# First version of a fused kernel: WKV cross-attention with layernorms, and a 4-bit feed-forward with LoRA folded into the weights, hand-synchronised over five engines

A Trainium2 kernel in raw Bass, reviewed for correctness before it was run.

## The reference

~~~python
import numpy as np
import jax
import jax.numpy as jnp
def _softmax(x, axis=-1):
    return jax.nn.softmax(x, axis=axis)
def _gelu(x):
    return jax.nn.gelu(x, approximate=True)
def _silu(x):
    return jax.nn.silu(x)
def _sigmoid(x):
    return jax.nn.sigmoid(x)
def _layernorm(x, axis=-1, eps=1e-05):
    m = jnp.mean(x, axis=axis, keepdims=True)
    v = jnp.var(x, axis=axis, keepdims=True)
    return (x - m) / jnp.sqrt(v + eps)
def _scatter_add(tgt, idx, src, axis=0):
    return tgt.at[idx].add(src)
def _segment_sum(src, seg, n):
    return jax.ops.segment_sum(src, seg, n)
kernel_name = 'mk_xattn_ffn_d1_seqx_r4_bcf1e5'
def setup_inputs(seed: int=0):
    np.random.seed(seed)
    _w = jnp.asarray
    def _rec_inputs():
        import jax
        import jax.numpy as jnp
        _rk = jax.random.key(seed)
        x = 0.000341 + 1 * jax.random.normal(jax.random.fold_in(_rk, 1), (16, 256, 512), jnp.float32)
        _lenS = 256 - jax.random.randint(jax.random.fold_in(_rk, 7), (16,), 0, max(1, 256 // 4) + 1, jnp.int32)
        _lenS2 = 256 - jax.random.randint(jax.random.fold_in(_rk, 8), (16,), 0, max(1, 256 // 4) + 1, jnp.int32)
        _ctx_2048P = jax.random.normal(jax.random.fold_in(_rk, 11), (16, 16, 512), jnp.float32)
        _ctx_2048c = jax.random.dirichlet(jax.random.fold_in(_rk, 511), 0.3 * jnp.ones((16,), jnp.float32), (16, 256))
        _ctx_2048t = jnp.einsum('bsk,bkd->bsd', _ctx_2048c, _ctx_2048P)
        _ctx_2048t = _ctx_2048t * jax.lax.rsqrt(jnp.mean(jnp.square(_ctx_2048t)) + 1e-12) * 0.953939
        ctx_2048 = -1.47943e-05 + 1.00017 * (_ctx_2048t + 0.3 * jax.random.normal(jax.random.fold_in(_rk, 611), (16, 256, 512), jnp.float32))
        return (x, ctx_2048)
    x, ctx_2048 = _rec_inputs()
    def _L0_xattn_setup():
        import jax, jax.numpy as jnp
        import numpy as np
        def _wkv(time_decay, time_first, k, v):
            w = -jnp.exp(time_decay)
            u = time_first
            B, T, C = k.shape
            aa = jnp.zeros((B, C), dtype=k.dtype)
            bb = jnp.zeros((B, C), dtype=k.dtype)
            pp = jnp.full((B, C), -1e+38, dtype=k.dtype)
            def step(carry, kv_t):
                aa, bb, pp = carry
                kt, vt = kv_t
                ww = u + kt
                q = jnp.maximum(pp, ww)
                e1 = jnp.exp(pp - q)
                e2 = jnp.exp(ww - q)
                y_t = (e1 * aa + e2 * vt) / (e1 * bb + e2)
                ww2 = pp + w
                q2 = jnp.maximum(ww2, kt)
                e1b = jnp.exp(ww2 - q2)
                e2b = jnp.exp(kt - q2)
                new_carry = (e1b * aa + e2b * vt, e1b * bb + e2b, q2)
                return (new_carry, y_t)
            ks = jnp.transpose(k, (1, 0, 2))
            vs = jnp.transpose(v, (1, 0, 2))
            _, ys = jax.lax.scan(step, (aa, bb, pp), (ks, vs))
            return jnp.transpose(ys, (1, 0, 2))
        key = jax.random.key(seed)
        k1, k2, k3, k4 = jax.random.split(key, 4)
        B, T, C = (8, 256, 512)
        return {'batch_size': B, 'seq_len': T, 'embedding_dim': C, 'time_decay': jax.random.normal(k1, (C,), dtype=jnp.float32), 'time_first': jax.random.normal(k2, (C,), dtype=jnp.float32), 'k': jax.random.normal(k3, (B, T, C), dtype=jnp.float32), 'v': jax.random.normal(k4, (B, T, C), dtype=jnp.float32)}
    _L0_xattn_all = _L0_xattn_setup()
    _L0_xattn_in = {k: v for k, v in _L0_xattn_all.items() if k in ('time_decay', 'time_first')}
    del _L0_xattn_all
    def _L0_ffn_setup():
        import jax, jax.numpy as jnp
        import numpy as np
        BLOCK = 64
        def dequant4bit(q, scale):
            return (q.astype(jnp.float32) - 7.5) * jnp.repeat(scale, BLOCK, axis=1)
        key = jax.random.key(seed)
        ks = jax.random.split(key, 11)
        B, S, D, H, R = (4, 512, 512, 2048, 16)
        return {'x1': jax.random.normal(ks[0], (B, S, D), jnp.float32), 'w_up_q': jax.random.randint(ks[1], (H, D), 0, 16, dtype=jnp.int32), 'w_up_scale': jax.random.uniform(ks[2], (H, D // BLOCK), jnp.float32) * 0.02, 'b_up': jax.random.normal(ks[3], (H,), jnp.float32) * 0.01, 'w_up_lora_a': jax.random.normal(ks[4], (D, R), jnp.float32) * 0.02, 'w_up_lora_b': jax.random.normal(ks[5], (R, H), jnp.float32) * 0.02, 'w_down_q': jax.random.randint(ks[6], (D, H), 0, 16, dtype=jnp.int32), 'w_down_scale': jax.random.uniform(ks[7], (D, H // BLOCK), jnp.float32) * 0.02, 'b_down': jax.random.normal(ks[8], (D,), jnp.float32) * 0.01, 'w_down_lora_a': jax.random.normal(ks[9], (H, R), jnp.float32) * 0.02, 'w_down_lora_b': jax.random.normal(ks[10], (R, D), jnp.float32) * 0.02}
    _L0_ffn_all = _L0_ffn_setup()
    _L0_ffn_in = {k: v for k, v in _L0_ffn_all.items() if k in ('w_up_q', 'w_up_scale', 'b_up', 'w_up_lora_a', 'w_up_lora_b', 'w_down_q', 'w_down_scale', 'b_down', 'w_down_lora_a', 'w_down_lora_b')}
    del _L0_ffn_all
    return {'x': x, 'ctx_2048': ctx_2048, 'L0_xattn_time_decay': _L0_xattn_in['time_decay'], 'L0_xattn_time_first': _L0_xattn_in['time_first'], 'L0_ffn_w_up_q': _L0_ffn_in['w_up_q'], 'L0_ffn_w_up_scale': _L0_ffn_in['w_up_scale'], 'L0_ffn_b_up': _L0_ffn_in['b_up'], 'L0_ffn_w_up_lora_a': _L0_ffn_in['w_up_lora_a'], 'L0_ffn_w_up_lora_b': _L0_ffn_in['w_up_lora_b'], 'L0_ffn_w_down_q': _L0_ffn_in['w_down_q'], 'L0_ffn_w_down_scale': _L0_ffn_in['w_down_scale'], 'L0_ffn_b_down': _L0_ffn_in['b_down'], 'L0_ffn_w_down_lora_a': _L0_ffn_in['w_down_lora_a'], 'L0_ffn_w_down_lora_b': _L0_ffn_in['w_down_lora_b']}
def reference(x, ctx_2048, L0_xattn_time_decay, L0_xattn_time_first, L0_ffn_w_up_q, L0_ffn_w_up_scale, L0_ffn_b_up, L0_ffn_w_up_lora_a, L0_ffn_w_up_lora_b, L0_ffn_w_down_q, L0_ffn_w_down_scale, L0_ffn_b_down, L0_ffn_w_down_lora_a, L0_ffn_w_down_lora_b):
    import jax
    import jax.numpy as jnp
    def _L0_xattn_ref(batch_size, seq_len, embedding_dim, time_decay, time_first, k, v):
        import jax, jax.numpy as jnp
        import numpy as np
        def _wkv(time_decay, time_first, k, v):
            w = -jnp.exp(time_decay)
            u = time_first
            B, T, C = k.shape
            aa = jnp.zeros((B, C), dtype=k.dtype)
            bb = jnp.zeros((B, C), dtype=k.dtype)
            pp = jnp.full((B, C), -1e+38, dtype=k.dtype)
            def step(carry, kv_t):
                aa, bb, pp = carry
                kt, vt = kv_t
                ww = u + kt
                q = jnp.maximum(pp, ww)
                e1 = jnp.exp(pp - q)
                e2 = jnp.exp(ww - q)
                y_t = (e1 * aa + e2 * vt) / (e1 * bb + e2)
                ww2 = pp + w
                q2 = jnp.maximum(ww2, kt)
                e1b = jnp.exp(ww2 - q2)
                e2b = jnp.exp(kt - q2)
                new_carry = (e1b * aa + e2b * vt, e1b * bb + e2b, q2)
                return (new_carry, y_t)
            ks = jnp.transpose(k, (1, 0, 2))
            vs = jnp.transpose(v, (1, 0, 2))
            _, ys = jax.lax.scan(step, (aa, bb, pp), (ks, vs))
            return jnp.transpose(ys, (1, 0, 2))
        assert seq_len <= 256
        return _wkv(time_decay, time_first, k, v)
    def _L0_ffn_ref(x1, w_up_q, w_up_scale, b_up, w_up_lora_a, w_up_lora_b, w_down_q, w_down_scale, b_down, w_down_lora_a, w_down_lora_b):
        import jax, jax.numpy as jnp
        import numpy as np
        BLOCK = 64
        def dequant4bit(q, scale):
            return (q.astype(jnp.float32) - 7.5) * jnp.repeat(scale, BLOCK, axis=1)
        w_up = dequant4bit(w_up_q, w_up_scale).T
        y1 = x1 @ w_up + b_up + x1 @ w_up_lora_a @ w_up_lora_b
        x2 = jax.nn.relu(y1)
        w_down = dequant4bit(w_down_q, w_down_scale).T
        y2 = x2 @ w_down + b_down + x2 @ w_down_lora_a @ w_down_lora_b
        return y2
    x = x + _L0_xattn_ref(16, 256, 512, L0_xattn_time_decay, L0_xattn_time_first, _layernorm(x, axis=-1), ctx_2048)
    x = x + _L0_ffn_ref(_layernorm(x, axis=-1), L0_ffn_w_up_q, L0_ffn_w_up_scale, L0_ffn_b_up, L0_ffn_w_up_lora_a, L0_ffn_w_up_lora_b, L0_ffn_w_down_q, L0_ffn_w_down_scale, L0_ffn_b_down, L0_ffn_w_down_lora_a, L0_ffn_w_down_lora_b)
    return x
_drawn_inputs = setup_inputs
def setup_inputs(seed=0):
    import zlib
    import numpy as np
    out = dict(_drawn_inputs(seed))
    spreads = {}
    factors = {'L0_ffn_b_up': 8.0, 'L0_ffn_b_down': 8.0}
    for name, (base, spread) in spreads.items():
        noise = np.random.default_rng([zlib.crc32(name.encode()), seed]).standard_normal(out[name].shape)
        drawn = base * np.exp(spread * noise) if base else spread * noise
        out[name] = jnp.asarray(drawn.astype(out[name].dtype))
    for name, factor in factors.items():
        out[name] = (out[name] * factor).astype(out[name].dtype)
    return out
~~~

## The kernel

A first version; none has passed the check yet.

The kernel processes two sequences (512 tokens) per trip. It runs the WKV recurrence as hardware scans in channel-major layout and the feed-forward as float32r matmuls on high and low halves, so that near-fp32 accuracy is kept. A prologue dequantises the weights, transposes them on TensorE, adds the LoRA product in PSUM and splits the sums into resident high and low parts, while the first pair's attention runs in between. After that, attention for pair p+1 is interleaved with the feed-forward of pair p, with semaphores alone ordering the engines.

~~~python
from contextlib import ExitStack
import concourse.bass as bass
from concourse import mybir
F32 = mybir.dt.float32
F32R = mybir.dt.float32r
I32 = mybir.dt.int32
ALU = mybir.AluOpType
ACT = mybir.ActivationFunctionType
P = 128
BATCH = 16
SEQ = 256
D = 512
HID = 2048
RANK = 16
BLOCK = 64
ZERO = 7.5
EPS = 1e-5
PAIR = 2 * SEQ
NPAIR = BATCH * SEQ // PAIR
KT = D // P
HT = HID // P
JT = PAIR // P
NB = D // BLOCK
DB = KT * (P // BLOCK)
LORA_DN = 32
BN = 6
def build(nc, x, ctx_t, decay, first, q_up, s_up, b_up, lora_rows, lora_cols, q_dn, s_dn, b_dn, out):
    xt = x.rearrange("(n j p) d -> n j p d", p=P, j=JT)
    ot = out.rearrange("(n j p) d -> n j p d", p=P, j=JT)
    vt = ctx_t.rearrange("(c p) (n t) -> n c p t", p=P, t=PAIR)
    with ExitStack() as ctx:
        def sb(name, shape, dt=F32):
            return ctx.enter_context(nc.sbuf_tensor(name, shape, dt))
        def psum(name):
            return ctx.enter_context(nc.psum_tensor(name, [P, 512], F32))
        def sem(name):
            return ctx.enter_context(nc.semaphore(name))
        up_hi = sb("up_hi", [P, KT, HID], F32R)
        up_lo = sb("up_lo", [P, KT, HID], F32R)
        dn_hi = sb("dn_hi", [P, HT, D], F32R)
        dn_lo = sb("dn_lo", [P, HT, D], F32R)
        wq_up = sb("wq_up", [P, 2, D])
        wq_dn = sb("wq_dn", [P, 2, D])
        sc_up = sb("sc_up", [P, HT, NB])
        sc_dn = sb("sc_dn", [P, HT, DB])
        lo_rows = sb("lo_rows", [LORA_DN + RANK, D])
        lo_cols = sb("lo_cols", [LORA_DN + RANK, 2, P])
        bias_up = sb("bias_up", [P, HT])
        bias_dn = sb("bias_dn", [P, D])
        ident = sb("ident", [P, P])
        par = sb("par", [P, 2, KT])
        base = sb("base", [P, KT])
        half = sb("half", [P, JT])
        expo = sb("expo", [P, 3, KT])
        omega = sb("omega", [P, KT])
        alpha = sb("alpha", [P, KT])
        beta = sb("beta", [P, KT])
        xin = sb("xin", [P, JT, D])
        mix = sb("mix", [P, JT, D])
        res = sb("res", [P, JT, D])
        st1 = sb("st1", [P, JT, BN])
        st2 = sb("st2", [P, JT, BN])
        mv1 = sb("mv1", [P, JT, 2])
        mv2 = sb("mv2", [P, JT, 2])
        var1 = sb("var1", [P, JT])
        var2 = sb("var2", [P, JT])
        rstd1 = sb("rstd1", [P, JT])
        rstd2 = sb("rstd2", [P, JT])
        neg1 = sb("neg1", [P, JT])
        shift1 = sb("shift1", [P, JT])
        vin = sb("vin", [P, 2, PAIR])
        ea = sb("ea", [P, PAIR])
        kv = sb("kv", [P, PAIR])
        kva = sb("kva", [P, PAIR])
        past = sb("past", [P, PAIR])
        den = sb("den", [P, PAIR])
        n_hi = sb("n_hi", [P, KT, PAIR], F32R)
        n_lo = sb("n_lo", [P, KT, PAIR], F32R)
        relu = sb("relu", [P, PAIR])
        h_hi = sb("h_hi", [P, 2, PAIR], F32R)
        h_lo = sb("h_lo", [P, 2, PAIR], F32R)
        turn = [psum("turn0"), psum("turn1")]
        y1 = [psum("y1_0"), psum("y1_1")]
        acc = [psum(f"acc{t}") for t in range(JT)]
        par_in = sem("par_in")
        scale_in = sem("scale_in")
        lora_in = sem("lora_in")
        bias_up_in = sem("bias_up_in")
        bias_dn_in = sem("bias_dn_in")
        qup_in = [sem(f"qup_in{s}") for s in range(2)]
        qdn_in = [sem(f"qdn_in{s}") for s in range(2)]
        col_in = [sem(f"col_in{s}") for s in range(2)]
        x_mix = [sem(f"x_mix{j}") for j in range(JT)]
        x_in = [sem(f"x_in{j}") for j in range(JT)]
        v_in = [sem(f"v_in{s}") for s in range(2)]
        stored = [sem(f"stored{j}") for j in range(JT)]
        const_set = sem("const_set")
        id_zero = sem("id_zero")
        id_done = sem("id_done")
        par_step = sem("par_step")
        par_done = sem("par_done")
        deq_done = sem("deq_done")
        wt_done = sem("wt_done")
        whi_done = sem("whi_done")
        wlo_done = sem("wlo_done")
        bn1_done = sem("bn1_done")
        mv1_done = sem("mv1_done")
        ln1_step = sem("ln1_step")
        ln1_done = sem("ln1_done")
        e_done = sem("e_done")
        et_done = sem("et_done")
        ea_done = sem("ea_done")
        kv_done = sem("kv_done")
        kva_done = sem("kva_done")
        pastb_done = sem("pastb_done")
        den_done = sem("den_done")
        rec_done = sem("rec_done")
        pasta_done = sem("pasta_done")
        num_done = sem("num_done")
        wkv_done = sem("wkv_done")
        yt_done = sem("yt_done")
        x1_done = sem("x1_done")
        bn2_done = sem("bn2_done")
        mv2_done = sem("mv2_done")
        ln2_step = sem("ln2_step")
        ln2_done = sem("ln2_done")
        n_done = sem("n_done")
        nt_done = sem("nt_done")
        nhi_done = sem("nhi_done")
        nlo_done = sem("nlo_done")
        up_done = sem("up_done")
        relu_done = sem("relu_done")
        hhi_done = sem("hhi_done")
        hlo_done = sem("hlo_done")
        down_done = sem("down_done")
        acc_done = sem("acc_done")
        res_done = sem("res_done")
        out_done = sem("out_done")
        block = ctx.enter_context(nc.Block())
        @block.sync
        def _(sp):
            def load_weights(i):
                if i >= 2:
                    sp.wait_ge(wt_done, 2 * (i - 1))
                sp.dma_start(wq_up[:, i % 2, :].bitcast(I32), q_up[i]).then_inc(qup_in[i % 2], 16)
                sp.dma_start(wq_dn[:, i % 2, :].bitcast(I32), q_dn[i]).then_inc(qdn_in[i % 2], 16)
                sp.dma_start(lo_cols[:, i % 2, :], lora_cols[i]).then_inc(col_in[i % 2], 16)
            def load_mix(q, j):
                sp.dma_start(mix[:, j, :], xt[q, j]).then_inc(x_mix[j], 16)
            def load_x(q, j):
                sp.dma_start(xin[:, j, :], xt[q, j]).then_inc(x_in[j], 16)
            def load_v(q, c):
                sp.dma_start(vin[:, c % 2, :], vt[q, c]).then_inc(v_in[c % 2], 16)
            for j in range(JT):
                load_mix(0, j)
            sp.dma_start(par[:, 0, :], decay).then_inc(par_in, 16)
            sp.dma_start(par[:, 1, :], first).then_inc(par_in, 16)
            load_v(0, 0)
            load_v(0, 1)
            sp.dma_start(sc_up[:], s_up).then_inc(scale_in, 16)
            sp.dma_start(sc_dn[:], s_dn).then_inc(scale_in, 16)
            sp.dma_start(lo_rows[:], lora_rows).then_inc(lora_in, 16)
            load_weights(0)
            load_weights(1)
            sp.dma_start(bias_up[:], b_up).then_inc(bias_up_in, 16)
            sp.dma_start(bias_dn[:], b_dn.broadcast_to([P, D])).then_inc(bias_dn_in, 16)
            for j in range(JT):
                load_x(0, j)
            for i in range(2, HT):
                load_weights(i)
                if i in (4, 6):
                    c = 2 + (i - 4) // 2
                    sp.wait_ge(kv_done, c - 1)
                    load_v(0, c)
            def pair(p, is_first, is_last):
                if not is_last:
                    q = p + 1
                    sp.wait_ge(nt_done, KT * q)
                    for j in range(JT):
                        load_mix(q, j)
                    sp.wait_ge(kv_done, KT * q)
                    load_v(q, 0)
                    load_v(q, 1)
                if not is_first:
                    for j in range(JT):
                        sp.wait_ge(out_done, JT * p - JT + j + 1)
                        sp.dma_start(ot[p - 1, j], res[:, j, :]).then_inc(stored[j], 16)
                if not is_last:
                    for j in range(JT):
                        sp.wait_ge(res_done, JT * p + j + 1)
                        load_x(q, j)
                    for c in range(2, KT):
                        sp.wait_ge(kv_done, KT * q + c - 1)
                        load_v(q, c)
            pair(0, True, False)
            with sp.Fori(1, NPAIR - 1) as p:
                pair(p, False, False)
            pair(NPAIR - 1, False, True)
            for j in range(JT):
                sp.wait_ge(out_done, JT * (NPAIR - 1) + j + 1)
                sp.dma_start(ot[NPAIR - 1, j], res[:, j, :]).then_inc(stored[j], 16)
            for j in range(JT):
                sp.wait_ge(stored[j], 16 * NPAIR)
        @block.gpsimd
        def _(pool):
            nc.gpsimd.memset(ident[:], 0.0).then_inc(id_zero, 1)
            nc.gpsimd.memset(base[:], 2.718281828459045).then_inc(const_set, 1)
            nc.gpsimd.memset(half[:], -0.5).then_inc(const_set, 1)
            pool.wait_ge(id_zero, 1)
            nc.gpsimd.affine_select(out=ident[:], in_=ident[:], compare_op=ALU.not_equal, fill=1.0, base=0,
                                    pattern=[[-1, P]], channel_multiplier=1).then_inc(id_done, 1)
            pool.wait_ge(par_in, 32)
            pool.wait_ge(const_set, 2)
            nc.gpsimd.tensor_tensor(expo[:, 0, :], base[:], par[:, 0, :], ALU.pow).then_inc(par_step, 1)
            nc.gpsimd.tensor_scalar(expo[:, 1, :], par[:, 1, :], 0.0, -1.0, ALU.max, ALU.mult).then_inc(par_step, 1)
            nc.gpsimd.tensor_scalar(expo[:, 2, :], par[:, 1, :], 0.0, None, ALU.min).then_inc(par_step, 1)
            pool.wait_ge(par_step, 3)
            nc.gpsimd.tensor_scalar(expo[:, 0, :], expo[:, 0, :], -1.0, None, ALU.mult).then_inc(par_step, 1)
            nc.gpsimd.tensor_tensor(alpha[:], base[:], expo[:, 1, :], ALU.pow).then_inc(par_done, 1)
            nc.gpsimd.tensor_tensor(beta[:], base[:], expo[:, 2, :], ALU.pow).then_inc(par_done, 1)
            pool.wait_ge(par_step, 4)
            nc.gpsimd.tensor_tensor(omega[:], base[:], expo[:, 0, :], ALU.pow).then_inc(par_done, 1)
            def ln1(q):
                pool.wait_ge(mv1_done, JT * q + JT)
                nc.gpsimd.tensor_scalar(var1[:], mv1[:, :, 1], EPS, None, ALU.add).then_inc(ln1_step, 1)
                nc.gpsimd.tensor_scalar(neg1[:], mv1[:, :, 0], -1.0, None, ALU.mult).then_inc(ln1_step, 1)
                pool.wait_ge(ln1_step, 3 * q + 2)
                nc.gpsimd.tensor_tensor(rstd1[:], var1[:], half[:], ALU.pow).then_inc(ln1_step, 1)
                pool.wait_ge(ln1_step, 3 * q + 3)
                nc.gpsimd.tensor_tensor(shift1[:], neg1[:], rstd1[:], ALU.mult).then_inc(ln1_done, 1)
            def ln2(q):
                pool.wait_ge(mv2_done, JT * q + JT)
                nc.gpsimd.tensor_scalar(var2[:], mv2[:, :, 1], EPS, None, ALU.add).then_inc(ln2_step, 1)
                pool.wait_ge(ln2_step, q + 1)
                nc.gpsimd.tensor_tensor(rstd2[:], var2[:], half[:], ALU.pow).then_inc(ln2_done, 1)
            def wkv(q, c):
                pool.wait_ge(num_done, KT * q + c + 1)
                y = mix[:, :, c * P:(c + 1) * P]
                nc.gpsimd.tensor_tensor(y, y, den[:].rearrange("p (j t) -> p j t", t=P),
                                        ALU.mult).then_inc(wkv_done, 1)
            def residual(p, j, is_first):
                if not is_first:
                    pool.wait_ge(stored[j], 16 * p)
                nc.gpsimd.tensor_tensor(res[:, j, :], xin[:, j, :], bias_dn[:], ALU.add).then_inc(res_done, 1)
            def hidden_lo(p, i, is_first):
                pool.wait_ge(hhi_done, HT * p + i + 1)
                if not is_first or i >= 2:
                    pool.wait_ge(down_done, HT * p + i - 1)
                nc.gpsimd.tensor_tensor(h_lo[:, i % 2, :], relu[:], h_hi[:, i % 2, :].bitcast(F32),
                                        ALU.subtract).then_inc(hlo_done, 1)
            ln1(0)
            for c in range(KT):
                wkv(0, c)
            ln2(0)
            pool.wait_ge(bias_dn_in, 16)
            def pair(p, is_first, is_last):
                for i in range(HT):
                    hidden_lo(p, i, is_first)
                    if i in (2, 3):
                        residual(p, 2 * (i - 2), is_first)
                        residual(p, 2 * (i - 2) + 1, is_first)
                    if is_last:
                        continue
                    q = p + 1
                    if i == 0:
                        ln1(q)
                    if i in (4, 5, 7, 8):
                        wkv(q, (4, 5, 7, 8).index(i))
                    if i == 12:
                        ln2(q)
            pair(0, True, False)
            with pool.Fori(1, NPAIR - 1) as p:
                pair(p, False, False)
            pair(NPAIR - 1, False, True)
        @block.scalar
        def _(act):
            def weight_hi(i):
                act.wait_ge(wt_done, 2 * i + 1)
                nc.scalar.activation(up_hi[:, :, i * P:(i + 1) * P],
                                     y1[0][:].rearrange("p (k h) -> p k h", h=P), ACT.Copy).then_inc(whi_done, 1)
                act.wait_ge(wt_done, 2 * i + 2)
                nc.scalar.activation(dn_hi[:, i, :], y1[1][:], ACT.Copy).then_inc(whi_done, 1)
            def exp_k(q, j):
                nc.scalar.activation(mix[:, j, :], mix[:, j, :], ACT.Exp, bias=shift1[:, j:j + 1],
                                     scale=rstd1[:, j:j + 1]).then_inc(e_done, 1)
            def exp_scaled(q, c, is_first):
                act.wait_ge(et_done, KT * q + c + 1)
                if not is_first or c >= 1:
                    act.wait_ge(pastb_done, 3 * (KT * q + c))
                nc.scalar.activation(ea[:], turn[c % 2][:], ACT.Copy, scale=alpha[:, c:c + 1]).then_inc(ea_done, 1)
            def kv_scaled(q, c, is_first):
                act.wait_ge(kv_done, KT * q + c + 1)
                if not is_first or c >= 1:
                    act.wait_ge(pasta_done, 3 * (KT * q + c))
                nc.scalar.activation(kva[:], kv[:], ACT.Copy, scale=alpha[:, c:c + 1]).then_inc(kva_done, 1)
            def norm_hi(q, k):
                act.wait_ge(nt_done, KT * q + k + 1)
                nc.scalar.activation(n_hi[:, k, :], turn[k % 2][:], ACT.Copy).then_inc(nhi_done, 1)
            def hidden(p, i, is_first):
                act.wait_ge(up_done, HT * p + i + 1)
                if not is_first or i >= 1:
                    act.wait_ge(hlo_done, HT * p + i)
                nc.scalar.activation(relu[:], y1[i % 2][:], ACT.Relu, bias=bias_up[:, i:i + 1]).then_inc(relu_done, 1)
                if not is_first or i >= 2:
                    act.wait_ge(down_done, HT * p + i - 1)
                act.wait_ge(relu_done, HT * p + i + 1)
                nc.scalar.activation(h_hi[:, i % 2, :], relu[:], ACT.Copy).then_inc(hhi_done, 1)
            act.wait_ge(ln1_done, 1)
            for j in range(JT):
                exp_k(0, j)
            act.wait_ge(par_done, 3)
            for i in range(HT):
                if i < KT:
                    exp_scaled(0, i, True)
                    kv_scaled(0, i, True)
                weight_hi(i)
            for k in range(KT):
                norm_hi(0, k)
            act.wait_ge(bias_up_in, 16)
            def pair(p, is_first, is_last):
                for i in range(HT):
                    hidden(p, i, is_first)
                    if is_last:
                        continue
                    q = p + 1
                    if i == 1:
                        act.wait_ge(ln1_done, q + 1)
                        for j in range(JT):
                            exp_k(q, j)
                    if 4 <= i < 4 + KT:
                        kv_scaled(q, i - 4, False)
                    if 3 <= i < 3 + KT:
                        exp_scaled(q, i - 3, False)
                if not is_last:
                    for k in range(KT):
                        norm_hi(q, k)
            pair(0, True, False)
            with act.Fori(1, NPAIR - 1) as p:
                pair(p, False, False)
            pair(NPAIR - 1, False, True)
        @block.vector
        def _(dve):
            def dequantise(i):
                up = wq_up[:, i % 2, :].rearrange("p (b e) -> p b e", e=BLOCK)
                dn = wq_dn[:, i % 2, :].rearrange("p (b e) -> p b e", e=BLOCK)
                dve.wait_ge(qup_in[i % 2], 16 * (i // 2 + 1))
                nc.vector.scalar_tensor_tensor(out=up, in0=up.bitcast(I32), scalar=-ZERO,
                                               in1=sc_up[:, i, :, None].broadcast_to([P, NB, BLOCK]),
                                               op0=ALU.add, op1=ALU.mult).then_inc(deq_done, 1)
                dve.wait_ge(qdn_in[i % 2], 16 * (i // 2 + 1))
                nc.vector.scalar_tensor_tensor(out=dn, in0=dn.bitcast(I32), scalar=-ZERO,
                                               in1=sc_dn[:, i, :, None].broadcast_to([P, DB, BLOCK]),
                                               op0=ALU.add, op1=ALU.mult).then_inc(deq_done, 1)
            def weight_lo(i):
                hi = up_hi[:, :, i * P:(i + 1) * P]
                dve.wait_ge(whi_done, 2 * i + 1)
                nc.vector.tensor_tensor(up_lo[:, :, i * P:(i + 1) * P], y1[0][:].rearrange("p (k h) -> p k h", h=P),
                                        hi.bitcast(F32), ALU.subtract).then_inc(wlo_done, 1)
                dve.wait_ge(whi_done, 2 * i + 2)
                nc.vector.tensor_tensor(dn_lo[:, i, :], y1[1][:], dn_hi[:, i, :].bitcast(F32),
                                        ALU.subtract).then_inc(wlo_done, 1)
            def stats1(q):
                for j in range(JT):
                    dve.wait_ge(x_mix[j], 16 * q + 16)
                    nc.vector.bn_stats(st1[:, j, :], mix[:, j, :]).then_inc(bn1_done, 1)
                for j in range(JT):
                    dve.wait_ge(bn1_done, JT * q + j + 1)
                    nc.vector.bn_aggr(mv1[:, j, :], st1[:, j, :]).then_inc(mv1_done, 1)
            def scan(state, step, c, done):
                for s in range(2):
                    a = s * SEQ
                    nc.vector.tensor_tensor_scan(state[:, a + 1:a + SEQ],
                                                 omega[:, c:c + 1].broadcast_to([P, SEQ - 1]),
                                                 step[:, a:a + SEQ - 1], 0.0, ALU.mult, ALU.add).then_inc(done, 1)
                nc.vector.tensor_copy(state[:, 0:PAIR:SEQ], step[:, 0:PAIR:SEQ]).then_inc(done, 1)
            def recurrence(q, c, is_first):
                e_t = turn[c % 2]
                done = KT * q + c
                dve.wait_ge(ea_done, done + 1)
                dve.wait_ge(v_in[c % 2], 32 * q + 16 * (c // 2 + 1))
                nc.vector.tensor_tensor(kv[:], e_t[:], vin[:, c % 2, :], ALU.mult).then_inc(kv_done, 1)
                scan(past, ea, c, pastb_done)
                if not is_first or c >= 1:
                    dve.wait_ge(wkv_done, done)
                dve.wait_ge(pastb_done, 3 * done + 3)
                nc.vector.scalar_tensor_tensor(out=den[:], in0=e_t[:], scalar=beta[:, c:c + 1], in1=past[:],
                                               op0=ALU.mult, op1=ALU.add).then_inc(den_done, 1)
                dve.wait_ge(den_done, done + 1)
                nc.vector.reciprocal(den[:], den[:]).then_inc(rec_done, 1)
                dve.wait_ge(kva_done, done + 1)
                scan(past, kva, c, pasta_done)
                dve.wait_ge(pasta_done, 3 * done + 3)
                nc.vector.scalar_tensor_tensor(out=mix[:, :, c * P:(c + 1) * P],
                                               in0=kv[:].rearrange("p (j t) -> p j t", t=P),
                                               scalar=beta[:, c:c + 1],
                                               in1=past[:].rearrange("p (j t) -> p j t", t=P),
                                               op0=ALU.mult, op1=ALU.add).then_inc(num_done, 1)
            def add_x(q, j):
                dve.wait_ge(x_in[j], 16 * q + 16)
                dve.wait_ge(yt_done, JT * q + j + 1)
                nc.vector.tensor_tensor(xin[:, j, :], turn[j % 2][:], xin[:, j, :], ALU.add).then_inc(x1_done, 1)
            def stats2(q, j):
                dve.wait_ge(x1_done, JT * q + j + 1)
                nc.vector.bn_stats(st2[:, j, :], xin[:, j, :]).then_inc(bn2_done, 1)
            def norm(q):
                for j in (0, 2):
                    add_x(q, j)
                    add_x(q, j + 1)
                    stats2(q, j)
                    stats2(q, j + 1)
                for j in range(JT):
                    dve.wait_ge(bn2_done, JT * q + j + 1)
                    nc.vector.bn_aggr(mv2[:, j, :], st2[:, j, :]).then_inc(mv2_done, 1)
                dve.wait_ge(ln2_done, q + 1)
                for j in range(JT):
                    nc.vector.tensor_scalar(mix[:, j, :], xin[:, j, :], mv2[:, j, 0:1], rstd2[:, j:j + 1],
                                            ALU.subtract, ALU.mult).then_inc(n_done, 1)
            def norm_lo(q, k):
                dve.wait_ge(nhi_done, KT * q + k + 1)
                nc.vector.tensor_tensor(n_lo[:, k, :], turn[k % 2][:], n_hi[:, k, :].bitcast(F32),
                                        ALU.subtract).then_inc(nlo_done, 1)
            def output(p, t):
                dve.wait_ge(res_done, JT * p + t + 1)
                dve.wait_ge(acc_done, JT * p + t + 1)
                nc.vector.tensor_tensor(res[:, t, :], acc[t][:], res[:, t, :], ALU.add).then_inc(out_done, 1)
            stats1(0)
            dve.wait_ge(scale_in, 32)
            dequantise(0)
            dequantise(1)
            dve.wait_ge(par_done, 3)
            for i in range(HT):
                if i < KT:
                    recurrence(0, i, True)
                if i == KT + 1:
                    norm(0)
                weight_lo(i)
                if i + 2 < HT:
                    dve.wait_ge(wt_done, 2 * i + 2)
                    dequantise(i + 2)
            for k in range(KT):
                norm_lo(0, k)
            def pair(p, is_last):
                if not is_last:
                    q = p + 1
                    stats1(q)
                    for c in range(KT):
                        recurrence(q, c, False)
                    norm(q)
                    for k in range(KT):
                        norm_lo(q, k)
                for t in range(JT):
                    output(p, t)
            pair(0, False)
            with dve.Fori(1, NPAIR - 1) as p:
                pair(p, False)
            pair(NPAIR - 1, True)
        @block.tensor
        def _(pe):
            def weights(i):
                cols = lo_cols[:, i % 2, :]
                pe.wait_ge(deq_done, 2 * i + 2)
                pe.wait_ge(col_in[i % 2], 16 * (i // 2 + 1))
                if i >= 1:
                    pe.wait_ge(wlo_done, 2 * i - 1)
                for k in range(KT):
                    nc.tensor.matmul(y1[0][:, k * P:(k + 1) * P], wq_up[:, i % 2, k * P:(k + 1) * P], ident[:],
                                     start=(k == 0), stop=False, is_transpose=True, skip_group_check=True)
                for k in range(KT):
                    last = nc.tensor.matmul(y1[0][:, k * P:(k + 1) * P], lo_rows[0:RANK, k * P:(k + 1) * P],
                                            cols[0:RANK, :], start=False, stop=(k == KT - 1), skip_group_check=True)
                last.then_inc(wt_done, 1)
                if i >= 1:
                    pe.wait_ge(wlo_done, 2 * i)
                for k in range(KT):
                    nc.tensor.matmul(y1[1][:, k * P:(k + 1) * P], wq_dn[:, i % 2, k * P:(k + 1) * P], ident[:],
                                     start=(k == 0), stop=False, is_transpose=True, skip_group_check=True)
                nc.tensor.matmul(y1[1][:], cols[LORA_DN:LORA_DN + RANK, :], lo_rows[LORA_DN:LORA_DN + RANK, :],
                                 start=False, stop=True, skip_group_check=True).then_inc(wt_done, 1)
            def turn_e(q, c, is_first):
                if c == 0:
                    pe.wait_ge(e_done, JT * q + JT)
                if c >= 2:
                    pe.wait_ge(den_done, KT * q + c - 1)
                elif not is_first:
                    pe.wait_ge(nlo_done, KT * q - 1 + c)
                for j in range(JT):
                    last = nc.tensor.transpose(turn[c % 2][:, j * P:(j + 1) * P], mix[:, j, c * P:(c + 1) * P], ident[:])
                last.then_inc(et_done, 1)
            def turn_y(q, j):
                if j == 0:
                    pe.wait_ge(wkv_done, KT * q + KT)
                if j >= 2:
                    pe.wait_ge(x1_done, JT * q + j - 1)
                else:
                    pe.wait_ge(den_done, KT * q + 3 + j)
                for c in range(KT):
                    last = nc.tensor.transpose(turn[j % 2][:, c * P:(c + 1) * P], mix[:, j, c * P:(c + 1) * P], ident[:])
                last.then_inc(yt_done, 1)
            def turn_n(q, k):
                if k == 0:
                    pe.wait_ge(n_done, JT * q + JT)
                if k >= 2:
                    pe.wait_ge(nlo_done, KT * q + k - 1)
                for j in range(JT):
                    last = nc.tensor.transpose(turn[k % 2][:, j * P:(j + 1) * P], mix[:, j, k * P:(k + 1) * P], ident[:])
                last.then_inc(nt_done, 1)
            def up(p, i, is_first):
                if i == 0:
                    pe.wait_ge(nlo_done, KT * p + KT)
                if not is_first or i >= 2:
                    pe.wait_ge(relu_done, HT * p + i - 1)
                cols = slice(i * P, (i + 1) * P)
                for k in range(KT):
                    nc.tensor.matmul(y1[i % 2][:], up_hi[:, k, cols], n_hi[:, k, :], start=(k == 0), stop=False)
                    nc.tensor.matmul(y1[i % 2][:], up_hi[:, k, cols], n_lo[:, k, :], start=False, stop=False)
                    last = nc.tensor.matmul(y1[i % 2][:], up_lo[:, k, cols], n_hi[:, k, :], start=False,
                                            stop=(k == KT - 1))
                last.then_inc(up_done, 1)
            def down(p, i, is_first):
                pe.wait_ge(hlo_done, HT * p + i + 1)
                for t in range(JT):
                    if i == 0 and not is_first:
                        pe.wait_ge(out_done, JT * p - JT + t + 1)
                    rows = slice(t * P, (t + 1) * P)
                    hi, lo = h_hi[:, i % 2, rows], h_lo[:, i % 2, rows]
                    nc.tensor.matmul(acc[t][:], hi, dn_hi[:, i, :], start=(i == 0), stop=False)
                    nc.tensor.matmul(acc[t][:], hi, dn_lo[:, i, :], start=False, stop=False)
                    last = nc.tensor.matmul(acc[t][:], lo, dn_hi[:, i, :], start=False, stop=(i == HT - 1))
                    if i == HT - 1:
                        last.then_inc(acc_done, 1)
                if i < HT - 1:
                    last.then_inc(down_done, 1)
                else:
                    nc.tensor.nop().then_inc(down_done, 1)
            pe.wait_ge(id_done, 1)
            pe.wait_ge(lora_in, 16)
            for i in range(HT):
                if i < KT:
                    turn_e(0, i, True)
                if i == KT + 1:
                    for j in range(JT):
                        turn_y(0, j)
                weights(i)
            for k in range(KT):
                turn_n(0, k)
            pe.wait_ge(wlo_done, 2 * HT)
            def pair(p, is_first, is_last):
                q = p + 1
                for i in range(HT):
                    if i == HT - 1 and not is_last:
                        turn_n(q, 0)
                        turn_n(q, 1)
                    up(p, i, is_first)
                    if not is_last and 3 <= i < 3 + KT:
                        turn_e(q, i - 3, False)
                    if not is_last and i in (10, 11):
                        turn_y(q, 2 * (i - 10))
                        turn_y(q, 2 * (i - 10) + 1)
                    if i >= 1:
                        down(p, i - 1, is_first)
                if not is_last:
                    turn_n(q, 2)
                    turn_n(q, 3)
                down(p, HT - 1, is_first)
            pair(0, True, False)
            with pe.Fori(1, NPAIR - 1) as p:
                pair(p, False, False)
            pair(NPAIR - 1, False, True)
def kernel(x, ctx_2048, L0_xattn_time_decay, L0_xattn_time_first, L0_ffn_w_up_q, L0_ffn_w_up_scale,
           L0_ffn_b_up, L0_ffn_w_up_lora_a, L0_ffn_w_up_lora_b, L0_ffn_w_down_q, L0_ffn_w_down_scale,
           L0_ffn_b_down, L0_ffn_w_down_lora_a, L0_ffn_w_down_lora_b):
    import numpy as np
    import concourse.bacc as bacc
    from concourse.bass_utils import run_bass_kernel_spmd
    def lay(a):
        return np.ascontiguousarray(a)
    gap = np.zeros((LORA_DN - RANK, 1), np.float32)
    a_up, b_up_l = np.asarray(L0_ffn_w_up_lora_a), np.asarray(L0_ffn_w_up_lora_b)
    a_dn, b_dn_l = np.asarray(L0_ffn_w_down_lora_a), np.asarray(L0_ffn_w_down_lora_b)
    rows = np.concatenate([a_up.T, gap.repeat(D, 1), b_dn_l])
    cols = np.concatenate([b_up_l, gap.repeat(HID, 1), a_dn.T])
    arrays = {
        "x": lay(np.asarray(x).reshape(BATCH * SEQ, D)),
        "ctx_t": lay(np.asarray(ctx_2048).transpose(2, 0, 1).reshape(D, BATCH * SEQ)),
        "decay": lay(np.asarray(L0_xattn_time_decay).reshape(KT, P).T),
        "first": lay(np.asarray(L0_xattn_time_first).reshape(KT, P).T),
        "q_up": lay(np.asarray(L0_ffn_w_up_q).reshape(HT, P, D)),
        "s_up": lay(np.asarray(L0_ffn_w_up_scale).reshape(HT, P, NB).transpose(1, 0, 2)),
        "b_up": lay(np.asarray(L0_ffn_b_up).reshape(HT, P).T),
        "lora_rows": lay(rows),
        "lora_cols": lay(cols.reshape(LORA_DN + RANK, HT, P).transpose(1, 0, 2)),
        "q_dn": lay(np.asarray(L0_ffn_w_down_q).reshape(KT, P, HT, P).transpose(2, 1, 0, 3).reshape(HT, P, D)),
        "s_dn": lay(np.asarray(L0_ffn_w_down_scale).reshape(KT, P, HT, P // BLOCK)
                    .transpose(1, 2, 0, 3).reshape(P, HT, DB)),
        "b_dn": lay(np.asarray(L0_ffn_b_down).reshape(1, D)),
    }
    nc = bacc.Bacc("TRN2", target_bir_lowering=False, num_devices=1)
    args = [nc.dram_tensor(f"in_{n}", a.shape, mybir.dt.from_np(a.dtype), kind="ExternalInput").ap()
            for n, a in arrays.items()]
    out = nc.dram_tensor("out", (BATCH * SEQ, D), F32, kind="ExternalOutput").ap()
    build(nc, *args, out)
    done = run_bass_kernel_spmd(nc, [{f"in_{n}": a for n, a in arrays.items()}], core_ids=[0])
    return done.results[0]["out"].reshape(BATCH, SEQ, D)
~~~

## The check

The check is the build for the chip, then a run in the instruction-level simulator with its race detector on. The run must end, and the outputs must be finite and agree with the reference within bounds. The ways it can end:

A. it passes
B. a data race: two accesses to the same memory (SBUF, PSUM or DRAM) that nothing orders, a PSUM bank conflict among them
C. a semaphore race: a wait that different increments can meet, or an increment or clear that is not ordered with a wait and can change what the wait sees
D. deadlock or hang: instructions wait on each other for ever, whether the build finds the cycle, the simulator stops, or the run times out
E. NaN or inf turns up in an output or on the way
F. wrong values: finite, but they differ from the reference by more than the check allows
G. a read of memory that was never written or still holds another tile's data, or an access out of bounds
H. the build refuses the kernel: no space, an operand or instruction that the hardware rules do not allow, or a check of the builder such as low-precision accumulation
I. the chip stops the program with an error

## The review, before the run

**Least trusted place: the prologue's load order on the sync queue.** The weight stream and the `vin` refills share one in-order instruction stream:
- `load_weights(i)` waits `wt_done >= 2 * (i - 1)`.
- `if i in (4, 6): c = 2 + (i - 4) // 2` places `load_v(0, 2)` after `load_weights(4)` and `load_v(0, 3)` after `load_weights(6)`.

Chunk 2. `load_weights(4)` needs `wt_done >= 6`, so weights(0..2) must be finished. weights(2) needs `wlo_done` 3 and 4 from `weight_lo(1)` and `deq_done` 6 from DVE trip 0. None of these depends on `recurrence(0, 2)`. The refill goes out.

Chunk 3:
- `load_weights(6)` needs `wt_done >= 10`, so both increments of weights(4).
- PE's weights(4) waits `wlo_done >= 2*4-1 = 7`, the first increment of `weight_lo(3)`.
- In DVE trip 3, `recurrence(0, i, True)` comes before `weight_lo(i)`.
- `recurrence(0, 3)` waits `v_in[1] >= 16 * (3 // 2 + 1) = 32`.
- `load_v(0, 1)` gives 16. The other 16 come only from `load_v(0, 3)`, which stands behind `load_weights(6)`.

The state freezes with these values:
- SP waits for `wt_done` 10 and has 8.
- PE waits for `wlo_done` 7 and has 6.
- DVE waits for `v_in[1]` 32 and has 16.
- ACT waits in `kv_scaled(0, 3)` for `kv_done` 4 and has 3.
- Pool waits for `num_done` 4.

No instruction that can still issue raises any of these semaphores: the loads of `pair(0, ...)` stand behind `load_weights(6)` on SP. The cycle is closed and independent of timing.

**What could fail earlier.**
- SBUF: the tensors sum to 212,032 bytes per partition, about 212.2 KB with 32-byte padding, against about 212,800. The Trainium skill's SBUF page gives about 208 KiB usable. It fits narrowly.
- PSUM: 2 `turn`, 2 `y1` and 4 `acc` banks make exactly 8.
- Weight accumulation: the first transpose clears the bank's bits, the next three overwrite their own columns, and the LoRA matmuls add. The skill's PSUM page says an fp32 transpose sets the written bits, so this holds.
- LoRA operands start at partitions 0 and 32, legal row groups. The gap rows are loaded as zeros.
- DVE instructions take at most one PSUM tensor input each. Pool takes none.
- Prologue orderings: `mix` goes DMA, `bn_stats`, `mv1_done`, `ln1_done`, `exp_k`, `e_done`, PE. `y1[0]` and `y1[1]` are read by ACT, then by DVE through `whi_done`, and reused only after `wlo_done`. `turn` reuse waits on `den_done`. No bank is shared by two engines at once.
- Same-engine read-after-write on DVE has waits (`pastb_done`, `den_done`, `pasta_done`). Rewriting `kv` and `past` after the numerator reads them relies on DVE order only, a write-after-read.
- DMA semaphores: two loads on one semaphore are either ordered by consumption (`v_in`, `qup_in`) or waited for in full (`par_in`, `scale_in` at 32).

**Later phases.**
- `nc.tensor.nop().then_inc(down_done, 1)` does not prove completion. The slot it guards is next written at i=1 of the next pair, after `up_done` for that i, and TensorE finishes matmuls in order. Closed.
- Steady-state `v_in` counts are 32 per pair per slot and match `32 * q + 16 * (c // 2 + 1)`. There the refills wait on `res_done` and `kv_done`, with no weight stream in front.
- `stored` reaches 16 per pair and `residual` waits `16 * p`. Consistent.

**Values.** `alpha`/`beta` scale both sums by the same factor, and beta/alpha = e^u. Copying `step` into slot 0 gives y0 = v0, as in the reference. The `q_dn`, `s_dn` and LoRA layouts agree with the dequantisation. The high/low split drops only the lo·lo term.

The remaining risk before the hang is a builder refusal, for example of an operand form in `activation` with `ACT.Copy` and a pointer scale, or of an indexing form, and a strict reading of the DVE write-after-read pairs.

A 0.02, B 0.04, C 0.01, D 0.83, E 0.01, F 0.01, G 0.01, H 0.06, I 0.01

Forecast: D

## The result

The version failed with a data race.

~~~text
RaceCondition: Single-core race (core 0)
WRITE(kv) without proper synchronization with prior op READ(kv) which is DVE instruction #22, but this WRITE is only synchronized with DVE instructions through #21.
Prior Instruction I-1157 : DVE TensorScalarPtr wait:S[pasta_done]>=3 out=[dt.float32@mix_set:[[2048, 128], [512, 4], [1, 128]]] in=[dt.float32@kv_set:[[512, 128], [1, 512]], dt.float32@beta_set:[[4, 128], [1, 1]], dt.float32@past_set:[[512, 128], [1, 512]]] op0=AluOpType.mult reverse0=False op1=AluOpType.add reverse1=False apply_transpose=False is_tensor_scalar_addr=False is_scalar_tensor_tensor=True is_tensor_tensor_scan=False negate_second_output=False  update:S[num_done]++1
Current Instruction I-1169 : DVE TensorTensor wait:S[v_in1]>=16 out=[dt.float32@kv_set:[[512, 128], [1, 512]]] in=[dt.float32@turn1_set:[[512, 128], [1, 512]], dt.float32@vin_set+512:[[1024, 128], [1, 512]]] op=AluOpType.mult  update:S[kv_done]++1
~~~

## The repair

A later version passed the same check. Against the failing version:

~~~diff
--- before.py
+++ after.py
@@ -51,6 +51,7 @@
         par = sb("par", [P, 2, KT])
         base = sb("base", [P, KT])
         half = sb("half", [P, JT])
+        eps = sb("eps", [P, JT])
         expo = sb("expo", [P, 3, KT])
         omega = sb("omega", [P, KT])
         alpha = sb("alpha", [P, KT])
@@ -105,6 +106,7 @@
         wlo_done = sem("wlo_done")
         bn1_done = sem("bn1_done")
         mv1_done = sem("mv1_done")
+        stats_there = sem("stats_there")
         ln1_step = sem("ln1_step")
         ln1_done = sem("ln1_done")
         e_done = sem("e_done")
@@ -167,11 +169,10 @@
             for j in range(JT):
                 load_x(0, j)
             for i in range(2, HT):
+                if i < KT:
+                    sp.wait_ge(kv_done, i - 1)
+                    load_v(0, i)
                 load_weights(i)
-                if i in (4, 6):
-                    c = 2 + (i - 4) // 2
-                    sp.wait_ge(kv_done, c - 1)
-                    load_v(0, c)
             def pair(p, is_first, is_last):
                 if not is_last:
                     q = p + 1
@@ -206,11 +207,12 @@
             nc.gpsimd.memset(ident[:], 0.0).then_inc(id_zero, 1)
             nc.gpsimd.memset(base[:], 2.718281828459045).then_inc(const_set, 1)
             nc.gpsimd.memset(half[:], -0.5).then_inc(const_set, 1)
+            nc.gpsimd.memset(eps[:], EPS).then_inc(const_set, 1)
             pool.wait_ge(id_zero, 1)
             nc.gpsimd.affine_select(out=ident[:], in_=ident[:], compare_op=ALU.not_equal, fill=1.0, base=0,
                                     pattern=[[-1, P]], channel_multiplier=1).then_inc(id_done, 1)
             pool.wait_ge(par_in, 32)
-            pool.wait_ge(const_set, 2)
+            pool.wait_ge(const_set, 3)
             nc.gpsimd.tensor_tensor(expo[:, 0, :], base[:], par[:, 0, :], ALU.pow).then_inc(par_step, 1)
             nc.gpsimd.tensor_scalar(expo[:, 1, :], par[:, 1, :], 0.0, -1.0, ALU.max, ALU.mult).then_inc(par_step, 1)
             nc.gpsimd.tensor_scalar(expo[:, 2, :], par[:, 1, :], 0.0, None, ALU.min).then_inc(par_step, 1)
@@ -222,7 +224,7 @@
             nc.gpsimd.tensor_tensor(omega[:], base[:], expo[:, 0, :], ALU.pow).then_inc(par_done, 1)
             def ln1(q):
                 pool.wait_ge(mv1_done, JT * q + JT)
-                nc.gpsimd.tensor_scalar(var1[:], mv1[:, :, 1], EPS, None, ALU.add).then_inc(ln1_step, 1)
+                nc.gpsimd.tensor_tensor(var1[:], mv1[:, :, 1], eps[:], ALU.add).then_inc(ln1_step, 1)
                 nc.gpsimd.tensor_scalar(neg1[:], mv1[:, :, 0], -1.0, None, ALU.mult).then_inc(ln1_step, 1)
                 pool.wait_ge(ln1_step, 3 * q + 2)
                 nc.gpsimd.tensor_tensor(rstd1[:], var1[:], half[:], ALU.pow).then_inc(ln1_step, 1)
@@ -230,7 +232,7 @@
                 nc.gpsimd.tensor_tensor(shift1[:], neg1[:], rstd1[:], ALU.mult).then_inc(ln1_done, 1)
             def ln2(q):
                 pool.wait_ge(mv2_done, JT * q + JT)
-                nc.gpsimd.tensor_scalar(var2[:], mv2[:, :, 1], EPS, None, ALU.add).then_inc(ln2_step, 1)
+                nc.gpsimd.tensor_tensor(var2[:], mv2[:, :, 1], eps[:], ALU.add).then_inc(ln2_step, 1)
                 pool.wait_ge(ln2_step, q + 1)
                 nc.gpsimd.tensor_tensor(rstd2[:], var2[:], half[:], ALU.pow).then_inc(ln2_done, 1)
             def wkv(q, c):
@@ -363,8 +365,9 @@
                 for j in range(JT):
                     dve.wait_ge(x_mix[j], 16 * q + 16)
                     nc.vector.bn_stats(st1[:, j, :], mix[:, j, :]).then_inc(bn1_done, 1)
+                dve.wait_ge(bn1_done, JT * q + JT)
+                dve.sem_inc(stats_there, 1)
                 for j in range(JT):
-                    dve.wait_ge(bn1_done, JT * q + j + 1)
                     nc.vector.bn_aggr(mv1[:, j, :], st1[:, j, :]).then_inc(mv1_done, 1)
             def scan(state, step, c, done):
                 for s in range(2):
@@ -378,6 +381,8 @@
                 done = KT * q + c
                 dve.wait_ge(ea_done, done + 1)
                 dve.wait_ge(v_in[c % 2], 32 * q + 16 * (c // 2 + 1))
+                if not is_first or c >= 1:
+                    dve.wait_ge(num_done, done)
                 nc.vector.tensor_tensor(kv[:], e_t[:], vin[:, c % 2, :], ALU.mult).then_inc(kv_done, 1)
                 scan(past, ea, c, pastb_done)
                 if not is_first or c >= 1:
@@ -408,8 +413,9 @@
                     add_x(q, j + 1)
                     stats2(q, j)
                     stats2(q, j + 1)
+                dve.wait_ge(bn2_done, JT * q + JT)
+                dve.sem_inc(stats_there, 1)
                 for j in range(JT):
-                    dve.wait_ge(bn2_done, JT * q + j + 1)
                     nc.vector.bn_aggr(mv2[:, j, :], st2[:, j, :]).then_inc(mv2_done, 1)
                 dve.wait_ge(ln2_done, q + 1)
                 for j in range(JT):
~~~

## Which parts matter

Each of these was run through the same check:

- only the part of the repair at lines 54 to 54 (from `expo = sb("expo", [P, 3, KT])`) of the failing version: failed with a data race, as before
- only the part of the repair at lines 108 to 174 (from `ln1_step = sem("ln1_step")`) of the failing version: failed with a data race, as before
- the repair without its part at lines 209 to 213 (from `pool.wait_ge(id_zero, 1)`) of the failing version: read memory that it had not written, or went out of bounds ("RuntimeError: Attempt to read data for sbuf tensor eps (id: 22) accessed memory that's uninitialized")
- the repair without its part at lines 225 to 225 (from `nc.gpsimd.tensor_scalar(var1[:], mv1[:, :, 1], EPS, None, ALU.add).the`) of the failing version: passed the check
- the repair without its part at lines 233 to 367 (from `nc.gpsimd.tensor_scalar(var2[:], mv2[:, :, 1], EPS, None, ALU.add).the`) of the failing version: passed the check
- the repair without its part at lines 381 to 412 (from `nc.vector.tensor_tensor(kv[:], e_t[:], vin[:, c % 2, :], ALU.mult).the`) of the failing version: failed with a data race, as before

## Why

The fault is a write-after-read on `kv` inside VectorE's own stream. In `recurrence`, the numerator reads `kv` and `past` and raises `num_done`. The next call opens with `nc.vector.tensor_tensor(kv[:], e_t[:], vin[:, c % 2, :], ALU.mult)`, behind only `dve.wait_ge(ea_done, done + 1)` and `dve.wait_ge(v_in[c % 2], ...)`. Between chunks 0 and 1 of pair 0, neither wait follows from the previous numerator finishing.

**Which instructions.** The prior operation waits `S[pasta_done]>=3`. That is `3 * done + 3` with `done` = 0, so pair 0, chunk 0. The current one reads `turn1` and `vin_set+512` and waits `S[v_in1]>=16`, so pair 0, chunk 1.

**Counting DVE instructions from 1:**
- `stats1(0)`: 1–8.
- Two `dequantise` calls: 9–12.
- `kv`: 13. First scan: 14–16. `den`: 17. Reciprocal: 18.
- Second scan: 19–21. Numerator: 22.

DVE's own `dve.wait_ge(pasta_done, 3 * done + 3)` proves #21 complete, which matches "only synchronized with DVE instructions through #21".

**Why no wait reaches #22:**
- `ea_done` 2 comes from `exp_scaled(0, 1)`, which waits `pastb_done` 3, that is #16.
- In between, `weight_lo(0)` waits on `whi_done` and `dequantise(2)` on `wt_done` 2. Those chains lead back to the `kv` product and the first dequantisation, both before #22.
- The only reader of `num_done` is Pool's `wkv`. Its `wkv_done` is awaited by `dve.wait_ge(wkv_done, done)`, but that stands after the `kv` write and after `scan(past, ea, c, pastb_done)`.

So the `wkv_done` wait orders the `den` rewrite and comes too late for `kv`. It is equally late for the first rewrite of `past`.

**What removes it.** The cure is `if not is_first or c >= 1:` with `dve.wait_ge(num_done, done)` before the `kv` write. `num_done` is raised once per chunk, so the value `done` means every earlier numerator has completed. Those instructions read both `kv` and `past`, so one wait orders both rewrites. It is a real ordering edge and does not merely hide the report. Leaving out lines 381–412 brings the race back. That part also holds the `bn2_done` change in `norm`, which first runs in prologue trip 5, after this write. The `num_done` wait on its own was not run.

**What has nothing to do with the race:**
- `stats_there` has no waiter.
- The `eps` tensor replaces an immediate. Leaving out the `var1` change passes, and so does leaving out the `var2` change together with the `bn1_done` rewrite. Both left out at once was not run.
- The `eps` memset is needed only because the repair reads `eps`; without it the run reads uninitialised memory.

**The moved `load_v`.** The part that moves it, applied alone, leaves the race. No run isolates its effect, but the code shows a second fault behind the first:
- On SP, `load_weights(6)` stands before `load_v(0, 3)` and waits `wt_done` 10.
- On DVE, `recurrence(0, 3)` stands before `weight_lo(3)` and waits `v_in[1]` 32, which needs `load_v(0, 3)`.
- On PE, `weights(4)` waits `wlo_done` 7, the first increment of `weight_lo(3)`, before it can complete `wt_done` 10.

This is a closed cycle by counting. Its hang was not run, because the race in chunk 1 stops the program before chunk 3. The repair issues `load_v(0, 3)` ahead of `load_weights(3)`, which opens the cycle.

## On a chip

Nothing shown settles whether the `kv` overwrite would do harm on a chip. The Trainium skill's page "VectorE: DVE Perf Modes" measures stale data only for same-engine read-after-write, not for a write after an earlier instruction's read. The load-order cycle, by the code alone and not run, would hang a chip as well.

## The review in hindsight

The review named the racing place but chose another letter. It wrote "Rewriting `kv` and `past` after the numerator reads them relies on DVE order only, a write-after-read." It then left B at 0.04.

What went unchecked was whether in-order issue on one engine counts as ordering for the race detector. The kernel gave a hint, though for read-after-write: DVE waits on its own semaphores before dependent DVE work, as with `pastb_done`, `den_done` and `pasta_done`.

The chain could have been closed on paper. The only waiter on `num_done` is Pool's `wkv`, and DVE's wait on `wkv_done` stands below both the `kv` write and the first scan into `past`.

Order in time was seen: the review put "a strict reading of the DVE write-after-read pairs" among the risks before the hang. The doubtful write is in prologue chunk 1, while the predicted freeze is in chunk 3, so if the write is an error at all, it comes first. The slip was the low weight given to it.

The deadlock derivation itself holds on re-counting: `wt_done` 10, `wlo_done` 7 and `v_in[1]` 32 close a cycle. The passing version moves that load and chunk 2's, though no run isolates the move.

## What to carry to other kernels

In hand-synchronised code, treat program order on one engine other than TensorE as no proof of order for a buffer that is rewritten. For each single-buffered scratch tensor, find for every reader a semaphore that shows it complete, its own or that of a later compute instruction on its engine, and check that a wait on it, direct or through a chain, stands before the next write; when reader and writer share an engine, check for such a wait or an explicit drain. Check where a wait stands as well as whether it exists: here `wkv_done` led back to the numerator but came after the writes that needed it. When two faults are in sight, place both on the timeline, since the one that is met first can decide how the run ends.
